# A change to a kernel

A Trainium2 kernel in Tile for eight cores. Each change is traced through the code before it is run; then its result is given, and at the end why.

## The inputs

From the reference program:

~~~python
kernel_name = 'mk_adaln_d1_jaxref_r8_6dfbe1'
~~~

The reference program's inputs, by name, type and shape, before any split over the cores:

~~~text
L0_attn_x: bfloat16 [4, 512, 128]
L0_attn_Wqkv: bfloat16 [384, 128]
L0_attn_bqkv: bfloat16 [384]
L0_attn_gq: bfloat16 [128]
L0_attn_gk: bfloat16 [128]
L0_attn_Wout: bfloat16 [128, 128]
L0_attn_bout: bfloat16 [128]
L0_attn_gout: bfloat16 [128]
L0_ffn_w_router: bfloat16 [8, 128]
L0_ffn_w_gate: bfloat16 [8, 256, 128]
L0_ffn_w_up: bfloat16 [8, 256, 128]
L0_ffn_w_down: bfloat16 [8, 128, 256]
L0_ffn_ln_gamma: bfloat16 [128]
L0_ffn_ln_beta: bfloat16 [128]
L0_c: bfloat16 [4, 128]
L0_wmod: bfloat16 [128, 768]
~~~

## The kernel

This version passes the check below. Lines that stand in the diff are not repeated here, as marked.

~~~python
import numpy as np
import concourse.bass as bass
from concourse import mybir
from concourse.libnrt import (
    PhysicalAddress,
    get_dma_mask_from_physical,
    logical_to_physical_core_id,
)
from concourse.masks import make_identity
F32 = mybir.dt.float32
BF16 = mybir.dt.bfloat16
ACT = mybir.ActivationFunctionType
ALU = mybir.AluOpType
P = 128
GROUPS = [list(range(8))]
NW = (4, 2, 2, 3, 4)
def input_shard_spec():
    return {
        "L0_attn_x": (("core_a", "core_b"), None, None),
        "L0_c": (("core_a", "core_b"), None),
    }
def _const_pack():
    eye = np.eye(P, dtype=np.float32)
    swap = np.roll(eye, 64, axis=1)
    kd_head = (np.arange(P) % 64) // 4
    vd_head = np.arange(P) // 8
    mask = (kd_head[:, None] == vd_head[None, :]).astype(np.float32)
    mask16 = (kd_head[:, None] == np.arange(16)[None, :]).astype(np.float32)
    return np.concatenate([eye, swap, 0.5 * eye, mask, mask16], axis=1)
def _rope():
    inv = 1.0 / (10000.0 ** (np.arange(0, 8, 2, dtype=np.float32) / 8.0))
    f = np.outer(np.arange(512, dtype=np.float32), inv).astype(np.float32)
# ... lines 33 to 47 stand in the diff
    def as_row(ap):
        return ap.rearrange("(o d) -> o d", o=1)
    def as_col(ap):
        return ap.rearrange("(p o) -> p o", o=1)
    with (
        tc.sbuf_pool(name="sb", bufs=1) as sb,
        tc.sbuf_pool(name="wk", bufs=3) as wk,
# ... lines 55 to 62 stand in the diff
            psml = p1.tile([P, 512], F32, tag="sml", name="psml")
            pdm = p1.tile([P, 512], F32, tag="dm", name="pdm")
            used = [0]
            def small(w, name):
                used[0] += w
                return psml[:, used[0] - w : used[0]]
            xs = t_([P, 4, P], BF16, "xs")
            ccol = t_([P, 1], BF16, "ccol")
            wmod = t_([P, 768], BF16, "wmod")
            wq = t_([P, 3, P], BF16, "wq")
            ident = t_([P, P], BF16, "ident")
            cp = t_([P, 528], BF16, "cp")
            eyeswap, ihalf = cp[:, 0:256], cp[:, 256:384]
            mask, mask16 = cp[:, 384:512], cp[:, 512:528]
            bv = t_([1, P], BF16, "bv")
            cols = t_([P, 4], BF16, "cols")
            gob = t_([P, 2], BF16, "gob")
            bo = t_([1, P], BF16, "bo")
            gbt = t_([P, 2, P], BF16, "gbt")
            wo = t_([P, 2, P], BF16, "wo")
            wr = t_([8, P], BF16, "wr")
            ropek = t_([P, 2, 2, 256], BF16, "ropek")
            ropeq = t_([P, 2, 256], BF16, "ropeq")
            x_o = t_([P, 2, P], BF16, "x_o")
            wgT = t_([P, 1, 2048], BF16, "wgT")
            wuT = t_([P, 1, 2048], BF16, "wuT")
            wdT = t_([P, 2, 1024], BF16, "wdT")
            epsc = t_([P, 5], F32, "epsc")
            V.memset(epsc[:, 0:1], 1e-5)
            zt = t_([P, 512], BF16, "zt")
            V.memset(zt[:], 0.0)
            V.memset(epsc[:, 1:2], 1.1920929e-07)
            V.memset(epsc[:, 2:3], 1.1920929e-07 * 1e-12)
            V.memset(epsc[:, 3:4], float(np.exp(-1.0)))
# ... lines 97 to 135 stand in the diff
            def rsqrt(out, in_, scale, eps):
                n = in_.shape[-1]
                sd = wk.tile([P, 4], F32, name="sd")
                S.activation(sd[:, 0:n], in_, ACT.Sqrt, scale=scale, bias=eps)
                return lambda: V.reciprocal(out, sd[:, 0:n])
            keep_warm(4)
            halfp = T.partition_id() % 2
            keep_warm(NW[0])
            sw = t_([P, 2], F32, "sw")
            sc32 = t_([P, 1], F32, "sc32")
            sc2 = t_([P, 2], BF16, "sc2")
# ... lines 147 to 159 stand in the diff
            xn = t_([P, 4, P], BF16, "xn")
            hT = t_([P, 4, P], BF16, "hT")
            def norm(i):
                V.tensor_scalar(xn[:, i, :], xs[:, i, :], mv[:, i, 0:1], rs[:, i : i + 1], op0=ALU.subtract, op1=ALU.mult)
            for i in (0, 1):
                V.bn_stats(st[:, i, :], xs[:, i, :])
# ... lines 166 to 246 stand in the diff
            sqq = t_([P, 256], BF16, "sqq")
            prod = t_([P, 2, 2, 256], BF16, "prod")
# ... lines 249 to 285 stand in the diff
                G.tensor_scalar(w[1][:, 0:n], ab, 0.5, None, op0=ALU.max)
                G.tensor_tensor(out, w[0][:, 0:n], w[1][:, 0:n], op=ALU.mult)
            gac = t_([P, 3], F32, "gac")
            gates(gac[:, 0:1], ga_, gaa[:], 1)
            G.tensor_tensor(gac[:, 1:2], gac[:, 0:1], gob[:, 0:1], op=ALU.mult)
            G.tensor_tensor(gac[:, 2:3], gac[:, 1:2], gob[:, 1:2], op=ALU.mult)
            gbc = t_([P, 1], BF16, "gbc")
            G.tensor_copy(gbc[:], gac[:, 2:3])
# ... lines 294 to 301 stand in the diff
            pkv = A([P, 129], F32, "pkv")
            for i in range(4):
                T.matmul(pkv[:], lhsT=kf[:, i, :], rhs=v1[:, i, :], start=(i == 0), stop=(i == 3))
            kvm = t_([P, 144], BF16, "kvm")
# ... lines 306 to 343 stand in the diff
            V.reciprocal(rden[:], den[:])
            at = t_([P, 2, P], BF16, "at")
            atT = t_([P, 256], BF16, "atT")
            paT = [A([P, P], BF16, f"paT{i}") for i in range(2)]
            po = [A([P, 256], F32, f"po{i}") for i in range(2)]
            for i in range(2):
                V.tensor_tensor(at[:, i, :].rearrange("p (h e) -> p h e", h=16), pden[:, i, 0:128].rearrange("p (h e) -> p h e", h=16), rden[:, i, :].unsqueeze(2).to_broadcast([P, 16, 8]), op=ALU.mult)
# ... lines 351 to 357 stand in the diff
            V.tensor_copy(atT[:, 128:256], paT[1][:])
            so = t_([P, 2], F32, "so")
            junk = t_([P, P], BF16, "junk")
            rro = t_([P, 2], F32, "rro")
            x2 = t_([P, 2, P], F32, "x2")
            st2 = t_([P, 2, 6], F32, "st2")
            mv2 = t_([P, 2, 2], F32, "mv2")
            rs2 = t_([P, 2], F32, "rs2")
            xh = t_([P, 2, P], BF16, "xh")
            h2T = t_([P, 2, P], BF16, "h2T")
            x2b = t_([P, 2, P], F32, "x2b")
            lg = t_([P, 2, 8], F32, "lg")
            mx = t_([P, 2, 8], F32, "mx")
            sm = t_([P, 2, 1], F32, "sm")
            z = t_([P, 2, 8], F32, "z")
            th = t_([P, 2, 8], F32, "th")
            ge = t_([P, 2, 8], F32, "ge")
            rw = t_([P, 2, 8], BF16, "rw")
            ro = []
            for i in range(2):
                T.matmul(po[i][:], lhsT=atT[:, i * 128 : i * 128 + 128], rhs=woT[:], start=False, stop=True)
            for i in range(2):
# ... lines 380 to 392 stand in the diff
            G.tensor_copy(woR[:, 0, :], rt[:, 1, :])
            G.tensor_tensor(woR[:, 1, :], rt[:, 1, :], woR[:, 0, :], op=ALU.subtract)
            ppr = small(16, "ppr")
            for i in range(2):
                for k in range(2):
                    T.matmul(ppr[:, 8 * i : 8 * i + 8], lhsT=atT[:, i * 128 : i * 128 + 128], rhs=woR[:, k, :], start=(k == 0), stop=(k == 1))
            gbr = t_([P, P], F32, "gbr")
            gates(gbr[:], gr[:], gm[:], P)
            gbg = t_([P, P], F32, "gbg")
# ... lines 402 to 456 stand in the diff
                    T.matmul(prw[:, k, :], lhsT=rw[:, i, 4 * s + k : 4 * s + k + 1].to_broadcast([P, P]), rhs=ihalf, start=True, stop=True)
            def scale(i, s, a, b):
                rwb = wk.tile([P, 4, P], BF16, name="rwb")
                S.activation(rwb[:, a:b, :], prws[i, s][:, a:b, :], ACT.Copy)
                for k in range(a, b, 2):
                    G.tensor_tensor(xsc[:, i, 4 * s + k : 4 * s + k + 2, :], h2T[:, i : i + 1, :].to_broadcast([P, 2, P]), rwb[:, k : k + 2, :], op=ALU.mult)
            def scale_v(i):
                V.tensor_tensor(xsc[:, i, 0:2, :], h2T[:, i : i + 1, :].to_broadcast([P, 2, P]), prws[i, 0][:, 0:2, :], op=ALU.mult)
            def up(u):
                i, q = u // 4, u % 4
                pu_ = A([P, 4, P], F32, "pu_")
                for j in range(4):
                    T.matmul(pu_[:, j, :], lhsT=wuT[:, 0, (4 * q + j) * 128 : (4 * q + j) * 128 + 128], rhs=xsc[:, i, 2 * q + j // 2, :], start=True, stop=True)
                hh = hhs[u] = wk.tile([P, 4, P], BF16, name="hh")
                V.tensor_tensor(hh[:].rearrange("p j c -> p (j c)"), sgs[u][:], pu_[:].rearrange("p j c -> p (j c)"), op=ALU.mult)
            def down(u):
                i, q = u // 4, u % 4
                if q == 0:
                    ys.append(p1.tile([P, P], F32, tag=["dm", "sml"][i], name=f"y{i}"))
                for j in range(4):
                    e, c = 2 * q + j // 2, j % 2
                    T.matmul(ys[i][:], lhsT=hhs[u][:, j, :], rhs=wdT[:, c, e * 128 : e * 128 + 128], start=(q == 0 and j == 0), stop=(q == 3 and j == 3))
# ... lines 479 to 531 stand in the diff
            V.bn_aggr(mvy[:, 1, :], sty[:, 1, :])
# ... lines 533 to 541 stand in the diff
                phys = [logical_to_physical_core_id(base + r, arm.node_id_4, trn_type="TRN2") for r in range(8)]
                me = phys[rank]
# ... lines 544 to 553 stand in the diff
~~~

## The check

Each version is built for the chip and then run in the instruction-level simulator with its race detector on. The run must end, and the outputs must be finite and agree with the reference within bounds. A version can fail by a data race, a semaphore race, a deadlock, NaN or inf, wrong values, a read of memory that it has not written, or a refusal by the build. The simulator fills memory that was never written with NaN and refuses most reads of bytes that still belong to an earlier tile. Tile gives a tile its slot at its first write; tiles of one tag take their slots in the order in which the code first writes them, while other ready work may be reordered; a deadlock over slots is found when the kernel is built. The race detector takes semaphore waits and drains, with what follows from them, as order. Queue order serves between TensorE's matmuls and transposes, except in the row-tile case below; on another engine it does not order a compute instruction's write after an earlier compute instruction's read, whatever the distance. It also counts as data races, when nothing orders them, two engines on one PSUM bank and 32-partition quadrant, reads included; two matmuls from different row tiles of one tiling mode into one bank and quadrant; and two Pool instructions in which different Q7 cores both read or both write the same 16 partitions, the cores being counted from each operand's start partition. A wait on an engine's compute instruction covers its earlier compute instructions. Most reads of SBUF or PSUM bytes last written under another tensor's name are refused, padding included.

## Change 1, to the kernel above

~~~diff
--- before.py
+++ after.py
@@ -33,15 +33,18 @@
     c, s = np.tile(np.cos(f), (1, 32)), np.tile(np.sin(f), (1, 32))
     s[:, 64:] *= -1.0
     t = np.stack([c, s])
-    t = t.reshape(2, 2, P, 2, P).transpose(1, 4, 0, 3, 2)
-    return np.ascontiguousarray(t.reshape(2 * P, 512))
+    k = t.reshape(2, 2, P, 2, P).transpose(1, 4, 0, 3, 2)
+    q = t.reshape(2, 2, 256, P).transpose(1, 3, 0, 2)
+    return np.ascontiguousarray(k.reshape(2 * P, 512)), np.ascontiguousarray(q.reshape(2 * P, 512))
 def kernel(tc, ins, outs):
     import ml_dtypes
     nc = tc.nc
     V, S, T, G, SP = nc.vector, nc.scalar, nc.tensor, nc.gpsimd, nc.sync
     bf = ml_dtypes.bfloat16
     cpack_d = nc.inline_tensor(_const_pack().astype(bf), name="cpack")
-    rope_d = nc.inline_tensor(_rope().astype(bf), name="rope")
+    rope_k, rope_q = _rope()
+    ropek_d = nc.inline_tensor(rope_k.astype(bf), name="rope_k")
+    ropeq_d = nc.inline_tensor(rope_q.astype(bf), name="rope_q")
     x_d, out_d = ins["L0_attn_x"], outs[0]
     wqkv_d = ins["L0_attn_Wqkv"]
     bqkv_d = ins["L0_attn_bqkv"]
@@ -55,8 +58,8 @@
     ):
         def t_(shape, dt, name):
             return sb.tile(shape, dt, name=name)
-        gath = t_([P, 8, 256], BF16, "gath")
-        mine = t_([P, 256], BF16, "mine")
+        gath = nc.dram_tensor("gath", [2, 8, P, P], BF16)
+        mine = [t_([P, P], BF16, f"mine{i}") for i in range(2)]
         with tc.manual_schedule(), tc.psum_pool(name="ps", bufs=6) as ps, tc.psum_pool(name="p1", bufs=1) as p1:
             def A(shape, dt, name):
                 return ps.tile(shape, dt, tag="a", name=name)
@@ -97,39 +100,34 @@
             V.memset(epsc[:, 4:5], -0.5)
             eps_ln, eps_rms, eps_q = epsc[:, 0:1], epsc[:, 1:2], epsc[:, 2:3]
             x_v = x_d[0, :, :].rearrange("(h p t) d -> p h t d", h=2, p=P, t=2)
+            warm = t_([P, 3], F32, "warm")
+            S.activation(warm[:, 0:1], eps_ln, ACT.Sqrt)
             with nc.allow_non_contiguous_dma(reason="small vectors"):
-                for h in range(2):
-                    SP.dma_start(xs[:, 2 * h : 2 * h + 2, :], x_v[:, h, :, :])
-                S.dma_start(ccol[:], as_col(ins["L0_c"][0, :]))
-                G.dma_start(wmod[:], ins["L0_wmod"][:, :])
+                G.dma_start(wmod[:, 0:256], ins["L0_wmod"][:, 0:256])
+                SP.dma_start(xs[:, 0:2, :], x_v[:, 0, :, :])
+                SP.dma_start(ccol[:], as_col(ins["L0_c"][0, :]))
+                SP.dma_start(xs[:, 2:4, :], x_v[:, 1, :, :])
                 SP.dma_start(wq[:], wqkv_d[:, :].rearrange("(j c) d -> c j d", j=3))
-                S.dma_start(cols[:, 0:2], bqkv_d[0:256].rearrange("(j p) -> p j", j=2))
-                S.dma_start(cols[:, 2:3], as_col(ins["L0_attn_gq"][:]))
-                S.dma_start(cols[:, 3:4], as_col(ins["L0_attn_gk"][:]))
+                SP.dma_start(cols[:, 0:2], bqkv_d[0:256].rearrange("(j p) -> p j", j=2))
                 SP.dma_start(cp[:], cpack_d[:, :])
-                SP.dma_start(ropek[:].rearrange("p h s t -> p h (s t)"), rope_d[:, :].rearrange("(h p) n -> p h n", h=2))
+                SP.dma_start(ropek[:].rearrange("p h s t -> p h (s t)"), ropek_d[:, :].rearrange("(h p) n -> p h n", h=2))
                 SP.dma_start(bv[:], as_row(bqkv_d[256:384]))
                 half = SP.partition_id() % 2
-                SP.dma_start(ropeq[:], rope_d[bass.ds(half * 128, 128), :].rearrange("p (s c) -> p s c", s=2))
-                SP.dma_start(x_o[:], x_d[0, bass.ds(half * 256, 256), :].rearrange("(p t) d -> p t d", t=2))
+                SP.dma_start(ropeq[:], ropeq_d[bass.ds(half * 128, 128), :].rearrange("p (s c) -> p s c", s=2))
+                SP.dma_start(x_o[:], x_d[0, bass.ds(half * 256, 256), :].rearrange("(t p) d -> p t d", t=2))
                 SP.dma_start(wo[:, 0, :], ins["L0_attn_Wout"][:, :])
                 SP.dma_start_transpose(wgT[:], ins["L0_ffn_w_gate"][:, :, :].rearrange("e f d -> (e f) d"))
                 SP.dma_start_transpose(wuT[:], ins["L0_ffn_w_up"][:, :, :].rearrange("e f d -> (e f) d"))
                 SP.dma_start_transpose(wdT[:], ins["L0_ffn_w_down"][:, :, :].rearrange("e d f -> (e d) f"))
-            warm = t_([P, 3], F32, "warm")
-            S.activation(warm[:, 0:1], eps_ln, ACT.Sqrt)
             make_identity(nc, ident[:])
-            onesf = t_([P, P], F32, "onesf")
-            V.memset(onesf[:], 1.0)
-            meanf = t_([P, P], F32, "meanf")
-            V.memset(meanf[:], -1.0 / P)
+            onesb = t_([P, P], BF16, "onesb")
+            V.memset(onesb[:], 1.0)
             ones_row = t_([1, P], BF16, "ones_row")
             V.memset(ones_row[:], 1.0)
             ones_col = t_([P, 1], BF16, "ones_col")
             V.memset(ones_col[:], 1.0)
             v1 = t_([P, 4, 129], BF16, "v1")
             V.memset(v1[:, :, 128:129], 1.0)
-            V.memset(gath[:], 0.0)
             def keep_warm(n, w=512):
                 for _ in range(n):
                     T.matmul(pdm[:, 0:w], lhsT=zt[:, 0:128], rhs=zt[:, 0:w], start=True, stop=True)
@@ -147,13 +145,14 @@
             st = t_([P, 4, 6], F32, "st")
             mv = t_([P, 4, 2], F32, "mv")
             rs = t_([P, 4], F32, "rs")
-            cf = t_([P, 1], F32, "cf")
             with nc.allow_non_contiguous_dma(reason="small vectors"):
+                G.dma_start(cols[:, 2:3], as_col(ins["L0_attn_gq"][:]))
+                G.dma_start(cols[:, 3:4], as_col(ins["L0_attn_gk"][:]))
+                G.tensor_tensor(sw[:, 0:1], epsc[:, 3:4], ccol[:], op=ALU.pow)
+                G.dma_start(wmod[:, 256:768], ins["L0_wmod"][:, 256:768])
+                G.dma_start(wr[:], ins["L0_ffn_w_router"][:, :])
                 G.dma_start(gob[:, 0:1], as_col(ins["L0_attn_gout"][:]))
-                G.tensor_copy(cf[:], ccol[:])
-                G.tensor_tensor(sw[:, 0:1], epsc[:, 3:4], cf[:], op=ALU.pow)
                 G.dma_start(gob[:, 1:2], as_col(ins["L0_attn_bout"][:]))
-                G.dma_start(wr[:], ins["L0_ffn_w_router"][:, :])
                 G.dma_start(bo[:], as_row(ins["L0_attn_bout"][:]))
                 for i, n in enumerate(["L0_ffn_ln_gamma", "L0_ffn_ln_beta"]):
                     G.dma_start(gbt[:, i, :], as_row(ins[n][:]).to_broadcast([P, P]))
@@ -166,81 +165,73 @@
             for i in (0, 1):
                 V.bn_aggr(mv[:, i, :], st[:, i, :])
             r01 = rsqrt(rs[:, 0:2], mv[:, 0:2, 1], 1.0, eps_ln)
-            for i in (2, 3):
-                V.bn_stats(st[:, i, :], xs[:, i, :])
+            V.bn_stats(st[:, 2, :], xs[:, 2, :])
+            V.tensor_scalar(sw[:, 1:2], sw[:, 0:1], 1.0, None, op0=ALU.add)
+            V.bn_stats(st[:, 3, :], xs[:, 3, :])
+            V.reciprocal(sw[:, 1:2], sw[:, 1:2])
             r01()
-            for i in (2, 3):
-                V.bn_aggr(mv[:, i, :], st[:, i, :])
+            V.bn_aggr(mv[:, 2, :], st[:, 2, :])
+            V.tensor_tensor(sc32[:], ccol[:], sw[:, 1:2], op=ALU.mult)
+            V.bn_aggr(mv[:, 3, :], st[:, 3, :])
             r23 = rsqrt(rs[:, 2:4], mv[:, 2:4, 1], 1.0, eps_ln)
+            V.tensor_copy(sc2[:, 0:1], sc32[:])
             norm(0)
-            V.tensor_scalar(sw[:, 1:2], sw[:, 0:1], 1.0, None, op0=ALU.add)
+            V.tensor_tensor(sc2[:, 1:2], sc32[:], sc2[:, 0:1], op=ALU.subtract)
             norm(1)
-            V.reciprocal(sw[:, 1:2], sw[:, 1:2])
             r23()
-            V.tensor_tensor(sc32[:], cf[:], sw[:, 1:2], op=ALU.mult)
             norm(2)
-            V.tensor_copy(sc2[:, 0:1], sc32[:])
             norm(3)
-            V.tensor_tensor(sc2[:, 1:2], sc32[:], sc2[:, 0:1], op=ALU.subtract)
             wT = t_([P, 384], BF16, "wT")
             pw = A([P, 384], F32, "pw")
+            ptr = [A([P, 2, P], BF16, f"ptr{h}") for h in range(2)]
+            def modcol(dst, blk, one=False):
+                for k in range(2):
+                    T.matmul(dst, lhsT=wmod[:, blk * 128 : blk * 128 + 128], rhs=sc2[:, k : k + 1], start=(k == 0), stop=(k == 1 and not one))
+                if one:
+                    T.matmul(dst, lhsT=ones_row[:], rhs=ones_row[0:1, 0:1], start=False, stop=True)
+            def flip(i):
+                T.transpose(ptr[i // 2][:, i % 2, :], xn[:, i, :], ident[:])
             ev, od = ident[:, bass.ds(0, 64, step=2)], ident[:, bass.ds(1, 64, step=2)]
             for j in range(2):
                 for b, m in enumerate([ev, od]):
                     T.matmul(pw[:, j * 128 + b * 64 : j * 128 + b * 64 + 64], lhsT=wq[:, j, :], rhs=m, start=True, stop=True)
             T.matmul(pw[:, 256:384], lhsT=wq[:, 2, :], rhs=ident[:], start=True, stop=True)
-            ptr = [A([P, 2, P], BF16, f"ptr{h}") for h in range(2)]
+            pm = small(5, "pm")
+            modcol(pm[:, 0:1], 0)
+            modcol(pm[:, 1:2], 1, True)
+            for i in range(4):
+                flip(i)
+            mcol = t_([P, 5], F32, "mcol")
+            S.activation(wT[:], pw[:], ACT.Copy)
+            S.activation(mcol[:, 0:2], pm[:, 0:2], ACT.Copy)
+            sa, ca1, sb_, cb1, ga_ = (mcol[:, i : i + 1] for i in range(5))
             pc = small(4, "pc")
             T.matmul(pc[0:64, 0:4], lhsT=ev, rhs=cols[:], start=True, stop=True)
             T.matmul(pc[64:128, 0:4], lhsT=od, rhs=cols[:], start=True, stop=True)
-            pwr = small(8, "pwr")
-            T.matmul(pwr[:, 0:8], lhsT=wr[:], rhs=ident[0:8, 0:8], start=True, stop=True)
-            S.activation(wT[:], pw[:], ACT.Copy)
+            S.activation(hT[:, 0:2, :], ptr[0][:], ACT.Identity, bias=sa, scale=ca1)
+            V.tensor_scalar(hT[:, 2:4, :], ptr[1][:], ca1, sa, op0=ALU.mult, op1=ALU.add)
             qc = t_([P, 4], F32, "qc")
             S.activation(qc[:], pc[:, 0:4], ACT.Copy)
             bq_, bk_, gq_, gk_ = (qc[:, i : i + 1] for i in range(4))
-            wrs = t_([P, 8], F32, "wrs")
-            S.activation(wrs[:], pwr[:, 0:8], ACT.Copy)
             Dk = t_([P, 2, P], BF16, "Dk")
             Dq = t_([P, 2, P], BF16, "Dq")
             Df = lambda D: D[:].rearrange("p s c -> p (s c)")
-            def flip(i):
-                T.transpose(ptr[i // 2][:, i % 2, :], xn[:, i, :], ident[:])
-            flip(0)
-            flip(1)
-            flip(2)
-            flip(3)
-            pm = small(5, "pm")
-            for j, blk in enumerate([0, 1, 3, 4, 2]):
-                for k in range(2):
-                    T.matmul(pm[:, j : j + 1], lhsT=wmod[:, blk * 128 : blk * 128 + 128], rhs=sc2[:, k : k + 1], start=(k == 0), stop=(k == 1))
-            pg = A([P, P], F32, "pg")
-            for k in range(2):
-                T.matmul(pg[:], lhsT=sc2[:, k : k + 1].to_broadcast([P, P]), rhs=wmod[:, 640:768], start=(k == 0), stop=(k == 1))
-            mcol = t_([P, 5], F32, "mcol")
-            mc1 = t_([P, 5], F32, "mc1")
-            S.activation(mcol[:], pm[:, 0:5], ACT.Copy)
-            S.activation(mc1[:], pm[:, 0:5], ACT.Identity, bias=onesf[:, 0:1])
-            gaa = t_([P, 1], F32, "gaa")
-            S.activation(gaa[:], pm[:, 4:5], ACT.Abs, scale=2.0)
-            sa, ca1, sb_, cb1, ga_ = mcol[:, 0:1], mc1[:, 1:2], mcol[:, 2:3], mc1[:, 3:4], mcol[:, 4:5]
-            S.activation(hT[:, 0:2, :], ptr[0][:], ACT.Identity, bias=sa, scale=ca1)
-            V.tensor_scalar(hT[:, 2:4, :], ptr[1][:], ca1, sa, op0=ALU.mult, op1=ALU.add)
             V.tensor_scalar(Df(Dk), eyeswap, gk_, None, op0=ALU.mult)
+            V.tensor_scalar(Df(Dq), eyeswap, gq_, None, op0=ALU.mult)
             pk = [A([P, 256], F32, f"pk{h}") for h in range(2)]
             pvv = A([P, 4, P], F32, "pvv")
             T.matmul(pvv[:], lhsT=ones_row[:], rhs=bv[:].unsqueeze(1).to_broadcast([1, 4, P]), start=True, stop=False)
-            gr = t_([P, P], F32, "gr")
-            gm = t_([P, P], F32, "gm")
-            S.activation(gr[:], pg[:], ACT.Copy)
-            S.activation(gm[:], pg[:], ACT.Abs, scale=2.0)
             hTf = hT[:].rearrange("p i c -> p (i c)")
             for h in range(2):
                 T.matmul(pk[h][:], lhsT=wT[:, 128:256], rhs=hTf[:, h * 256 : h * 256 + 256], start=True, stop=True)
             pq = A([P, 256], F32, "pq")
-            T.matmul(pq[:], lhsT=wT[:, 0:128], rhs=hTf[:, bass.ds(halfp * 256, 256)], start=True, stop=True)
+            T.matmul(pq[:], lhsT=wT[:, 0:128], rhs=hTf[:, bass.ds(halfp * 256, 256)].rearrange("p (b t a) -> p t a b", b=2, t=2), start=True, stop=True)
             for i in range(4):
                 T.matmul(pvv[:, i, :], lhsT=hT[:, i, :], rhs=wT[:, 256:384], start=False, stop=(i == 3))
+            for j, blk in enumerate([3, 4, 2]):
+                modcol(pm[:, 2 + j : 3 + j], blk, j == 1)
+            pwr = small(8, "pwr")
+            T.matmul(pwr[:, 0:8], lhsT=wr[:], rhs=ident[0:8, 0:8], start=True, stop=True)
             ke = t_([P, 2, 256], BF16, "ke")
             qe = t_([P, 256], BF16, "qe")
             sqk = t_([P, 2, 256], BF16, "sqk")
@@ -249,37 +240,47 @@
             prodq = t_([P, 2, 256], BF16, "prodq")
             kf = t_([P, 4, P], BF16, "kf")
             rk = t_([P, 4], F32, "rk")
+            gaa = t_([P, 1], F32, "gaa")
+            wrs = t_([P, 8], F32, "wrs")
+            gr = t_([P, P], F32, "gr")
+            gm = t_([P, P], F32, "gm")
             S.activation(ke[:, 0, :], pk[0][:], ACT.Identity, bias=bk_)
             V.tensor_scalar(ke[:, 1, :], pk[1][:], bk_, None, op0=ALU.add)
             for h in range(2):
                 S.activation(sqk[:, h, :], ke[:, h, :], ACT.Square)
+            S.activation(mcol[:, 2:5], pm[:, 2:5], ACT.Copy)
+            S.activation(gaa[:], pm[:, 4:5], ACT.Abs, scale=2.0)
+            S.activation(wrs[:], pwr[:, 0:8], ACT.Copy)
             for h in range(2):
                 V.tensor_tensor(prod[:, h, :, :], ke[:, h : h + 1, :].to_broadcast([P, 2, 256]), ropek[:, h, :, :], op=ALU.mult)
             V.tensor_scalar(qe[:], pq[:], bq_, None, op0=ALU.add)
-            V.tensor_scalar(Df(Dq), eyeswap, gq_, None, op0=ALU.mult)
             V.tensor_tensor(prodq[:], qe[:].unsqueeze(1).to_broadcast([P, 2, 256]), ropeq[:], op=ALU.mult)
             kr = [A([P, 2, P], F32, f"kr{h}") for h in range(2)]
             pssk = small(4, "pssk")
-            rks = []
-            for h in range(2):
+            def rotate(h):
                 for t in range(2):
                     for s in range(2):
                         T.matmul(kr[h][:, t, :], lhsT=prod[:, h, s, t * 128 : t * 128 + 128], rhs=Dk[:, s, :], start=(s == 0), stop=(s == 1))
-                for t in range(2):
-                    T.matmul(pssk[:, 2 * h + t : 2 * h + t + 1], lhsT=sqk[:, h, t * 128 : t * 128 + 128], rhs=ones_col[:], start=True, stop=True)
-                rks.append(rsqrt(rk[:, 2 * h : 2 * h + 2], pssk[:, 2 * h : 2 * h + 2], 1.0 / 128, eps_rms))
-                S.activation(v1[:, 2 * h : 2 * h + 2, 0:128], pvv[:, 2 * h : 2 * h + 2, :], ACT.Copy)
+            rotate(0)
+            for i in range(4):
+                T.matmul(pssk[:, i : i + 1], lhsT=sqk[:, i // 2, (i % 2) * 128 : (i % 2) * 128 + 128], rhs=ones_col[:], start=True, stop=True)
+            rotate(1)
+            S.activation(v1[:, 0:2, 0:128], pvv[:, 0:2, :], ACT.Copy)
+            rks = rsqrt(rk[:], pssk[:, 0:4], 1.0 / 128, eps_rms)
+            S.activation(v1[:, 2:4, 0:128], pvv[:, 2:4, :], ACT.Copy)
+            pg = A([P, P], F32, "pg")
+            for k in range(2):
+                T.matmul(pg[:], lhsT=sc2[:, k : k + 1].to_broadcast([P, P]), rhs=wmod[:, 640:768], start=(k == 0), stop=(k == 1))
             pqr = A([P, 256], F32, "pqr")
             for s in range(2):
                 T.matmul(pqr[:], lhsT=Dq[:, s, :], rhs=prodq[:, s, :], start=(s == 0), stop=(s == 1))
-            rks[0]()
-            V.tensor_scalar(kf[:, 0, :], kr[0][:, 0, :], 0.0, rk[:, 0:1], op0=ALU.max, op1=ALU.mult)
-            rks[1]()
-            S.activation(kf[:, 1, :], kr[0][:, 1, :], ACT.Relu, scale=rk[:, 1:2])
-            V.tensor_scalar(kf[:, 2, :], kr[1][:, 0, :], 0.0, rk[:, 2:3], op0=ALU.max, op1=ALU.mult)
-            S.activation(kf[:, 3, :], kr[1][:, 1, :], ACT.Relu, scale=rk[:, 3:4])
+            rks()
+            for i in range(1, 4):
+                V.tensor_scalar(kf[:, i, :], kr[i // 2][:, i % 2, :], 0.0, rk[:, i : i + 1], op0=ALU.max, op1=ALU.mult)
+            S.activation(kf[:, 0, :], kr[0][:, 0, :], ACT.Relu, scale=rk[:, 0:1])
+            V.tensor_tensor(sqq[:], qe[:], qe[:], op=ALU.mult)
             qfT = t_([P, 256], BF16, "qfT")
-            V.tensor_scalar(qfT[:], pqr[:], 0.0, None, op0=ALU.max)
+            S.activation(qfT[:], pqr[:], ACT.Relu)
             def gates(out, g, ab, n):
                 w = [wk.tile([P, P], F32, name=f"gw{k}") for k in range(2)]
                 G.tensor_scalar(w[0][:, 0:n], g, 0.0, -0.5, op0=ALU.is_ge, op1=ALU.add)
@@ -294,8 +295,11 @@
             wrf = t_([P, 2, 8], F32, "wrf")
             G.tensor_scalar(wrf[:, 0, :], wrs[:], cb1, None, op0=ALU.mult)
             G.tensor_scalar(wrf[:, 1, :], wrs[:], sb_, None, op0=ALU.mult)
+            wfh = t_([P, 2, 16], BF16, "wfh")
+            wff = wrf[:].rearrange("p a b -> p (a b)")
+            G.tensor_copy(wfh[:, 0, :], wff)
+            G.tensor_tensor(wfh[:, 1, :], wff, wfh[:, 0, :], op=ALU.subtract)
             G.tensor_scalar(wo[:, 1, :], wo[:, 0, :], gac[:, 1:2], None, op0=ALU.mult)
-            G.tensor_tensor(sqq[:], qe[:], qe[:], op=ALU.mult)
             pxo = A([P, 256], BF16, "pxo")
             for i in range(2):
                 T.transpose(pxo[:, i * 128 : i * 128 + 128], x_o[:, i, :], ident[:])
@@ -306,38 +310,42 @@
             V.tensor_scalar(kvm[:, 128:144], mask16, pkv[:, 128:129], None, op0=ALU.mult)
             V.tensor_tensor(kvm[:, 0:128], pkv[:, 0:128], mask, op=ALU.mult)
             pwo = A([P, 256], F32, "pwo")
-            for b in range(2):
-                T.matmul(pwo[:, b * 128 : b * 128 + 128], lhsT=wo[:, b, :], rhs=ident[:], start=True, stop=True)
+            T.matmul(pwo[:, 0:128], lhsT=wo[:, 0, :], rhs=ident[:], start=True, stop=True)
             pss = small(2, "pss")
             for i in range(2):
                 T.matmul(pss[:, i : i + 1], lhsT=sqq[:, i * 128 : i * 128 + 128], rhs=ones_col[:], start=True, stop=True)
-            pct = small(16, "pct")
-            T.matmul(pct[:, 0:8], lhsT=meanf[:], rhs=wrf[:, 0, :], start=True, stop=True)
-            T.matmul(pct[:, 8:16], lhsT=onesf[:], rhs=wrf[:, 1, :], start=True, stop=True)
+            eq = t_([P, 2], F32, "eq")
+            S.activation(eq[:], pss[:, 0:2], ACT.Sqrt, scale=1e-12 / 128, bias=eps_q)
+            xoT = t_([P, 256], BF16, "xoT")
+            S.activation(xoT[:], pxo[:], ACT.Copy)
+            gr = t_([P, P], F32, "gr")
+            gm = t_([P, P], F32, "gm")
+            S.activation(gr[:], pg[:], ACT.Copy)
+            S.activation(gm[:], pg[:], ACT.Abs, scale=2.0)
+            keep_warm(NW[1], 128)
+            pden = A([P, 2, 144], F32, "pden")
+            for i in range(2):
+                T.matmul(pden[:, i, :], lhsT=qfT[:, i * 128 : i * 128 + 128], rhs=kvm[:], start=True, stop=True)
+            T.matmul(pwo[:, 128:256], lhsT=wo[:, 1, :], rhs=ident[:], start=True, stop=True)
             pbo = small(128, "pbo")
             T.matmul(pbo[0:1, :], lhsT=gbc[:], rhs=ident[:], start=True, stop=True)
-            eq = t_([P, 2], F32, "eq")
-            S.activation(eq[:], pss[:, 0:2], ACT.Sqrt, scale=1e-12 / 128, bias=eps_q)
-            cc1 = t_([P, 2, 8], F32, "cc1")
-            S.activation(cc1[:].rearrange("p a b -> p (a b)"), pct[:, 0:16], ACT.Copy)
+            pct = small(16, "pct")
+            for k in range(2):
+                T.matmul(pct[:, 0:16], lhsT=onesb[:], rhs=wfh[:, k, :], start=(k == 0), stop=(k == 1))
             bor = t_([1, P], BF16, "bor")
             S.activation(bor[:], pbo[0:1, :], ACT.Copy)
             woT = t_([P, 256], BF16, "woT")
             S.activation(woT[:], pwo[:], ACT.Copy)
-            xoT = t_([P, 256], BF16, "xoT")
-            S.activation(xoT[:], pxo[:], ACT.Copy)
-            keep_warm(NW[1], 256)
-            pden = A([P, 2, 144], F32, "pden")
-            for i in range(2):
-                T.matmul(pden[:, i, :], lhsT=qfT[:, i * 128 : i * 128 + 128], rhs=kvm[:], start=True, stop=True)
+            cc1 = t_([P, 2, 8], F32, "cc1")
+            S.activation(cc1[:, 0, :], pct[:, 0:8], ACT.Copy, scale=-1.0 / 128)
+            S.activation(cc1[:, 1, :], pct[:, 8:16], ACT.Copy)
             wrc = t_([P, 3, 8], F32, "wrc")
             G.tensor_tensor(wrc[:, 0, :], cc1[:, 0, :], wrf[:, 0, :], op=ALU.add)
-            G.tensor_scalar(wrc[:, 1, :], wrc[:, 0, :], gac[:, 1:2], None, op0=ALU.mult)
-            G.tensor_scalar(wrc[:, 2, :], wrc[:, 0, :], gac[:, 2:3], None, op0=ALU.mult)
-            wrh = t_([P, 2, 8], BF16, "wrh")
-            wrl = t_([P, 2, 8], BF16, "wrl")
-            G.tensor_copy(wrh[:], wrc[:, 0:2, :])
-            G.tensor_tensor(wrl[:], wrc[:, 0:2, :], wrh[:], op=ALU.subtract)
+            G.tensor_tensor(wrc[:, 1:3, :], wrc[:, 0:1, :].to_broadcast([P, 2, 8]), gac[:, 1:3].unsqueeze(2).to_broadcast([P, 2, 8]), op=ALU.mult)
+            wrh = t_([P, 3, 8], BF16, "wrh")
+            wrl = t_([P, 3, 8], BF16, "wrl")
+            G.tensor_copy(wrh[:], wrc[:])
+            G.tensor_tensor(wrl[:], wrc[:], wrh[:], op=ALU.subtract)
             den = t_([P, 2, 16], F32, "den")
             V.tensor_tensor(den[:], pden[:, :, 128:144], eq[:].unsqueeze(2).to_broadcast([P, 2, 16]), op=ALU.add)
             rden = t_([P, 2, 16], F32, "rden")
@@ -351,7 +359,7 @@
             for i in range(2):
                 T.matmul(po[i][:, 0:128], lhsT=ones_row[:], rhs=bo[:], start=True, stop=False)
                 T.matmul(po[i][:, 128:256], lhsT=ones_row[:], rhs=bor[:], start=False, stop=False)
-            keep_warm(NW[2], 256)
+            keep_warm(NW[2], 128)
             for i in range(2):
                 T.transpose(paT[i][:], at[:, i, :], ident[:])
             S.activation(atT[:, 0:128], paT[0][:], ACT.Copy)
@@ -380,13 +388,14 @@
                 S.activation(junk[:], po[i][:, 0:128], ACT.Square, accum_out=so[:, i : i + 1])
                 ro.append(rsqrt(rro[:, i : i + 1], so[:, i : i + 1], 1.0 / 128, eps_rms))
             pc2 = small(32, "pc2")
-            T.matmul(pc2[:, 0:8], lhsT=onesf[:], rhs=wrc[:, 2, :], start=True, stop=True)
+            T.matmul(pc2[:, 0:8], lhsT=onesb[:], rhs=wrh[:, 2, :], start=True, stop=False)
+            T.matmul(pc2[:, 0:8], lhsT=onesb[:], rhs=wrl[:, 2, :], start=False, stop=True)
             T.matmul(pc2[:, 8:16], lhsT=wo[:, 0, :], rhs=wrh[:, 1, :], start=True, stop=False)
             T.matmul(pc2[:, 8:16], lhsT=wo[:, 0, :], rhs=wrl[:, 1, :], start=False, stop=True)
             for i in range(2):
                 T.matmul(pc2[:, 16 + 8 * i : 24 + 8 * i], lhsT=xoT[:, i * 128 : i * 128 + 128], rhs=wrh[:, 0, :], start=True, stop=False)
                 T.matmul(pc2[:, 16 + 8 * i : 24 + 8 * i], lhsT=xoT[:, i * 128 : i * 128 + 128], rhs=wrl[:, 0, :], start=False, stop=True)
-            keep_warm(NW[3], 512)
+            keep_warm(NW[3], 128)
             rt = t_([P, 4, 8], F32, "rt")
             S.activation(rt[:].rearrange("p a b -> p (a b)"), pc2, ACT.Copy)
             woR = t_([P, 2, 8], BF16, "woR")
@@ -402,55 +411,68 @@
             G.tensor_tensor(gbg[:], gbr[:], gbt[:, 0, :], op=ALU.mult)
             gbb = t_([P, P], F32, "gbb")
             G.tensor_tensor(gbb[:], gbr[:], gbt[:, 1, :], op=ALU.mult)
-            keep_warm(NW[4], 512)
-            r2 = []
+            keep_warm(NW[4], 128)
             def resid(i):
                 V.scalar_tensor_tensor(x2[:, i, :], po[i][:, 128:256], rro[:, i : i + 1], x_o[:, i, :], op0=ALU.mult, op1=ALU.add)
             def normed(i):
                 V.tensor_scalar(xh[:, i, :], x2[:, i, :], mv2[:, i, 0:1], rs2[:, i : i + 1], op0=ALU.subtract, op1=ALU.mult)
+            def logit_a(i):
+                V.scalar_tensor_tensor(lg[:, i, :], lg[:, i, :], rro[:, i : i + 1], rt[:, 2 + i, :], op0=ALU.mult, op1=ALU.add)
+            def logit_b(i):
+                V.scalar_tensor_tensor(lg[:, i, :], lg[:, i, :], rs2[:, i : i + 1], cc1[:, 1, :], op0=ALU.mult, op1=ALU.add)
+            def modulated(i):
+                V.tensor_scalar(h2T[:, i, :], ptr2[i][:], cb1, sb_, op0=ALU.mult, op1=ALU.add)
+            def middle(i):
+                V.tensor_scalar(sm[:, i, :], mx[:, i, 0:1], mx[:, i, 1:2], -0.5, op0=ALU.add, op1=ALU.mult)
+                V.tensor_scalar(ge[:, i, :], lg[:, i, :], mx[:, i, 1:2], None, op0=ALU.is_ge)
+            def tanh(i):
+                S.activation(th[:, i, :], lg[:, i, :], ACT.Tanh, bias=sm[:, i, :])
+            def weight(i):
+                V.scalar_tensor_tensor(rw[:, i, :], th[:, i, :], 1.0, ge[:, i, :], op0=ALU.add, op1=ALU.mult)
             ro[0]()
             resid(0)
             ro[1]()
             V.bn_stats(st2[:, 0, :], x2[:, 0, :])
+            V.tensor_tensor(lg[:], ppr[:, 0:16].rearrange("p (i e) -> p i e", i=2), rt[:, 0:1, :].to_broadcast([P, 2, 8]), op=ALU.add)
+            V.bn_aggr(mv2[:, 0, :], st2[:, 0, :])
+            r20 = rsqrt(rs2[:, 0:1], mv2[:, 0, 1:2], 1.0, eps_ln)
+            S.activation(warm[:, 1:2], mv2[:, 0, 1:2], ACT.Silu)
             resid(1)
-            V.bn_aggr(mv2[:, 0, :], st2[:, 0, :])
-            r2.append(rsqrt(rs2[:, 0:1], mv2[:, 0, 1:2], 1.0, eps_ln))
+            logit_a(0)
+            r20()
             V.bn_stats(st2[:, 1, :], x2[:, 1, :])
-            V.tensor_tensor(lg[:], ppr[:, 0:16].rearrange("p (i e) -> p i e", i=2), rt[:, 0:1, :].to_broadcast([P, 2, 8]), op=ALU.add)
+            normed(0)
+            logit_b(0)
+            ptr2 = [A([P, P], BF16, f"ptr2{i}") for i in range(2)]
+            T.transpose(ptr2[0][:], xh[:, 0, :], ident[:])
             V.bn_aggr(mv2[:, 1, :], st2[:, 1, :])
-            r2.append(rsqrt(rs2[:, 1:2], mv2[:, 1, 1:2], 1.0, eps_ln))
-            S.activation(warm[:, 1:2], mv2[:, 1, 1:2], ACT.Silu)
-            r2[0]()
-            V.scalar_tensor_tensor(lg[:, 0, :], lg[:, 0, :], rro[:, 0:1], rt[:, 2, :], op0=ALU.mult, op1=ALU.add)
-            normed(0)
-            r2[1]()
-            V.scalar_tensor_tensor(lg[:, 1, :], lg[:, 1, :], rro[:, 1:2], rt[:, 3, :], op0=ALU.mult, op1=ALU.add)
+            ve = t_([P, 1], F32, "ve")
+            G.tensor_scalar(ve[:], mv2[:, 1, 1:2], 1e-5, None, op0=ALU.add)
+            G.tensor_tensor(rs2[:, 1:2], ve[:], epsc[:, 4:5], op=ALU.pow)
+            V.max(mx[:, 0, :], lg[:, 0, :])
+            modulated(0)
+            middle(0)
+            tanh(0)
+            logit_a(1)
+            weight(0)
             normed(1)
-            ptr2 = [A([P, P], BF16, f"ptr2{i}") for i in range(2)]
-            for i in range(2):
-                T.transpose(ptr2[i][:], xh[:, i, :], ident[:])
-            V.scalar_tensor_tensor(lg[:, 0, :], lg[:, 0, :], rs2[:, 0:1], cc1[:, 1, :], op0=ALU.mult, op1=ALU.add)
-            V.tensor_scalar(h2T[:, 0, :], ptr2[0][:], cb1, sb_, op0=ALU.mult, op1=ALU.add)
-            V.scalar_tensor_tensor(lg[:, 1, :], lg[:, 1, :], rs2[:, 1:2], cc1[:, 1, :], op0=ALU.mult, op1=ALU.add)
-            V.max(mx[:, 0, :], lg[:, 0, :])
-            V.tensor_scalar(h2T[:, 1, :], ptr2[1][:], cb1, sb_, op0=ALU.mult, op1=ALU.add)
-            V.max(mx[:, 1, :], lg[:, 1, :])
-            G.tensor_copy(gath[:, 0, 0:16], x2[:, 0, 0:16])
+            logit_b(1)
+            T.transpose(ptr2[1][:], xh[:, 1, :], ident[:])
+            SP.dma_start(gath[0, 0, 0:1, 0:8], xh[0:1, 0, 0:8])
             for i in range(2):
                 G.tensor_tensor(x2b[:, i, :], x2[:, i, :], gbb[:], op=ALU.add)
-            V.tensor_tensor(sm[:], mx[:, :, 0:1], mx[:, :, 1:2], op=ALU.add)
-            V.tensor_tensor(ge[:], lg[:], mx[:, :, 1:2].to_broadcast([P, 2, 8]), op=ALU.is_ge)
-            V.scalar_tensor_tensor(z[:], lg[:], 2.0, sm[:].to_broadcast([P, 2, 8]), op0=ALU.mult, op1=ALU.subtract)
             ys = []
             xsc = t_([P, 2, 8, P], BF16, "xsc")
             sgs, prws, hhs = {}, {}, {}
+            pgs, pus = {}, {}
             def gate(u):
                 i, q = u // 4, u % 4
-                pg_ = A([P, 4, P], F32, "pg_")
+                pgs[u] = A([P, 4, P], F32, "pg_")
                 for j in range(4):
-                    T.matmul(pg_[:, j, :], lhsT=wgT[:, 0, (4 * q + j) * 128 : (4 * q + j) * 128 + 128], rhs=h2T[:, i, :], start=True, stop=True)
-                sg = sgs[u] = t_([P, 512], BF16, f"sg{u}")
-                S.activation(sg[:], pg_[:], ACT.Silu)
+                    T.matmul(pgs[u][:, j, :], lhsT=wgT[:, 0, (4 * q + j) * 128 : (4 * q + j) * 128 + 128], rhs=h2T[:, i, :], start=True, stop=True)
+            def silu(u):
+                sgs[u] = t_([P, 512], BF16, f"sg{u}")
+                S.activation(sgs[u][:], pgs[u][:], ACT.Silu)
             def spread(i, s):
                 prw = prws[i, s] = A([P, 4, P], F32, "prw")
                 for k in range(4):
@@ -479,53 +501,60 @@
             sty = t_([P, 2, 6], F32, "sty")
             mvy = t_([P, 2, 2], F32, "mvy")
             yg = t_([P, 2, P], F32, "yg")
-            yf = t_([P, P], F32, "yf")
             sdy = t_([P, 2], F32, "sdy")
             rry = t_([P, 2], F32, "rry")
             nmy = t_([P, 1], F32, "nmy")
-            gate(0)
-            gate(1)
-            S.activation(th[:], z[:], ACT.Tanh, scale=0.5)
-            V.scalar_tensor_tensor(rw[:], th[:], 1.0, ge[:], op0=ALU.add, op1=ALU.mult)
+            for u in range(4):
+                gate(u)
+            silu(0)
             spread(0, 0)
             scale_v(0)
+            V.max(mx[:, 1, :], lg[:, 1, :])
+            modulated(1)
+            middle(1)
+            spread(0, 1)
             scale(0, 0, 2, 4)
-            gate(2)
-            spread(0, 1)
+            silu(1)
             scale(0, 1, 0, 4)
-            gate(3)
             up(0)
             gate(4)
+            silu(2)
+            tanh(1)
+            weight(1)
+            silu(3)
             up(1)
-            down(0)
             spread(1, 0)
             scale(1, 0, 0, 4)
+            down(0)
             up(2)
+            gate(5)
+            silu(4)
+            up(3)
+            spread(1, 1)
+            silu(5)
+            scale(1, 1, 0, 4)
             down(1)
-            gate(5)
-            spread(1, 1)
-            scale(1, 1, 0, 4)
-            up(3)
+            gate(6)
+            silu(6)
+            up(4)
             down(2)
-            gate(6)
-            up(4)
+            up(5)
+            gate(7)
+            silu(7)
+            S.activation(warm[:, 2:3], sgs[7][:, 0:1], ACT.Sqrt, scale=0.0, bias=eps_ln)
             down(3)
-            S.activation(yf[:], ys[0][:], ACT.Copy)
-            gate(7)
-            up(5)
-            V.bn_stats(sty[:, 0, :], yf[:])
+            up(6)
+            V.bn_stats(sty[:, 0, :], ys[0][:])
             V.bn_aggr(mvy[:, 0, :], sty[:, 0, :])
             G.tensor_scalar(sdy[:, 0:1], mvy[:, 0, 1:2], 1e-5, None, op0=ALU.add)
             G.tensor_tensor(rry[:, 0:1], sdy[:, 0:1], epsc[:, 4:5], op=ALU.pow)
             G.tensor_scalar(nmy[:], mvy[:, 0, 0:1], rry[:, 0:1], -1.0, op0=ALU.mult, op1=ALU.mult)
-            S.activation(warm[:, 2:3], sgs[7][:, 0:1], ACT.Sqrt, scale=0.0, bias=eps_ln)
-            S.activation(yg[:, 0, :], yf[:], ACT.Identity, scale=rry[:, 0:1], bias=nmy[:])
+            S.activation(yg[:, 0, :], ys[0][:], ACT.Identity, scale=rry[:, 0:1], bias=nmy[:])
             G.tensor_tensor(yg[:, 0, :], yg[:, 0, :], gbg[:], op=ALU.mult)
-            G.tensor_tensor(mine[:, 0:128], yg[:, 0, :], x2b[:, 0, :], op=ALU.add)
+            G.tensor_tensor(mine[0][:], yg[:, 0, :], x2b[:, 0, :], op=ALU.add)
             down(4)
-            up(6)
+            up(7)
             down(5)
-            up(7)
             down(6)
             down(7)
             V.bn_stats(sty[:, 1, :], ys[1][:])
@@ -533,9 +562,8 @@
             S.activation(sdy[:, 1:2], mvy[:, 1, 1:2], ACT.Sqrt, bias=eps_ln)
             V.scalar_tensor_tensor(yg[:, 1, :], ys[1][:], mvy[:, 1, 0:1], gbg[:], op0=ALU.subtract, op1=ALU.mult)
             V.reciprocal(rry[:, 1:2], sdy[:, 1:2])
-            V.scalar_tensor_tensor(mine[:, 128:256], yg[:, 1, :], rry[:, 1:2], x2b[:, 1, :], op0=ALU.mult, op1=ALU.add)
-        with tc.collective(replica_groups=GROUPS, shared_outs=[gath[:]], sems=1) as cc:
-            (recv,) = cc.sems
+            V.scalar_tensor_tensor(mine[1][:], yg[:, 1, :], rry[:, 1:2], x2b[:, 1, :], op0=ALU.mult, op1=ALU.add)
+        with tc.collective(replica_groups=GROUPS, shared_outs=[gath[:]], sems=2) as cc:
             for arm in tc.SwitchCoreId([mybir.EngineType.Pool], n=512):
                 rank = arm.logical % 8
                 base = arm.logical - rank
@@ -544,10 +572,14 @@
                 if rank == 0:
                     cc.wait_entry_barrier(synchronizes=[gath[:]])
                     total = sum(bin(get_dma_mask_from_physical(p, me)).count("1") for p in phys[1:])
-                    cc.wait_inc(recv, total, acquire=[gath[:]])
+                    for i in range(2):
+                        cc.wait_inc(cc.sems[i], total, acquire=[gath[i, 1:8]])
                 else:
                     pa = PhysicalAddress.from_phys(phys[0])
-                    cc.remote_dma(gath[:, rank, :], mine[:], remote_sem=recv, pid=pa.pnc, routing_id=pa.rid, dma_engine_mask=get_dma_mask_from_physical(me, phys[0]))
-        o_v = out_d[:, :, :].rearrange("b (h p t) d -> p (b h) (t d)", h=2, p=P, t=2)
-        SP.dma_start(o_v[:, 0, :], mine[:])
-        SP.dma_start(o_v[:, 1:8, :], gath[:, 1:8, :])
+                    for i in range(2):
+                        cc.remote_dma(gath[i, rank], mine[i][:], remote_sem=cc.sems[i], pid=pa.pnc, routing_id=pa.rid, dma_engine_mask=get_dma_mask_from_physical(me, phys[0]))
+        o_v = out_d[:, :, :].rearrange("b (h t p) d -> t (b h) p d", h=2, p=P, t=2)
+        for i in range(2):
+            SP.dma_start(o_v[i, 0], mine[i][:])
+        for i in range(2):
+            SP.dma_start(o_v[i, 1:8], gath[i, 1:8])
~~~

### Trace

1. The hunks, in order.
- Rope: `_rope` returns a key table and a query table, with two inline tensors.
- `gath` moves from an SBUF tile to DRAM `[2, 8, P, P]`. `mine` becomes two `[P, P]` tiles.
- Loads: reordered, `wmod` split, some moved from S to SP or G, `x_o` viewed `(t p)`. `onesf`, `meanf` and `memset(gath)` go; `onesb` comes.
- `cf` is dropped; `ccol` is used directly.
- Modulation: `modcol` with an added 1, `pm` filled in two parts, `pq` rhs reordered.
- Middle: new places for `pg`, `pwr`, `sqq`; `qfT` now on S; one `rks`; `gr` and `gm` made twice; `wfh`, three-row `wrh`/`wrl`.
- Router and FFN: per-half helpers, `gate` split from `silu`, new order of `up`, `down`, `spread`.
- Tail: two semaphores, two remote DMAs per sending rank, four output DMAs.

2. Do query tokens, query rope and residual rows agree? A half of `hTf` has column 128·b + 64·t + a, holding token 2·(64t+a) + b. The view `"p (b t a) -> p t a b"` emits index 128t + 2a + b, which is that token number: first trip 0 to 0, column 128 to index 1, last 255 to 255. The q table is `reshape(2, 2, 256, P).transpose(1, 3, 0, 2)`, rows h·128+d, columns s·256+token. `x_o` holds token t·128+p. The output view `"b (h t p) d -> t (b h) p d"` stores the same. The keys keep (t, p) order in both `hT` and `ropek`. Values agree.

3. Is that rhs legal? It has 256 columns in bf16, three free dims of steps 64, 1, 128, all inside one partition row. The output is 256 fp32, half a bank. Its shape differs from `[P, 256]` in rank. `S.activation(sg[:], pg_[:], ...)` shows only that activation tolerates such a difference; for matmul the printed lines leave a small doubt.

4. Does `modcol` break accumulation in `psml`? Each `start=True` clears bits over the bank, but the groups run one after another on TensorE: k=0, k=1, then `ones_row` with `start=False`. No group in that bank is open across another. `pc2`, `pct`, `pbo` and `ppr` are also consecutive groups. The `ones_row` matmul has K=1 and its neighbours K=128, so they are not two row tiles of one tiling mode. The widths sum to 5+4+8+4+2+128+16+32+16 = 215 of 512. Blocks `[3, 4, 2]` land in columns 2, 3, 4, matching `sb_, cb1, ga_`, with 1 added to column 3 only. This closes.

5. Is a bank of `psml` read by S while TensorE writes it? `S.activation(mcol[:, 0:2], pm[:, 0:2])` precedes the `pc` matmuls in code, and all are slices of one tile, so the dependency tracking by bank orders them. Closed.

6. Can the six "a" slots deadlock? The first writes are pw, ptr0, ptr1, pvv, pk0, pk1, then pq, which takes pw's slot after `wT`. kr0 and kr1 take the ptr slots after `hT`. pg, pqr and pxo take those of pk0, pk1, pq after `ke` and `qe`. pkv takes pvv's after `v1`. pwo and pden take kr0 and kr1 after `kf`. po0, po1, paT0, paT1 take those freed by `qfT`, `kvm`, `xoT`, `gr`/`gm`. No release needs a later TensorE instruction.

7. In the FFN: ptr2[0], ptr2[1], pg0 to pg3 make exactly six, once `resid` and the squares free po. prw00 takes ptr2[0]'s slot after `modulated(0)`. prw01 takes one from `silu(0)` or `modulated(1)`; the latter sits on V behind `scale_v(0)`, which needs only prw00. `gate(4)` can take pg1's slot after `silu(1)`. prw10 needs `weight(1)`, behind `tanh(1)` on S and `hh` 0 on V, both fed by earlier matmuls. No cycle.

8. `hh` has three buffers: hh3 needs `down(0)`, issued before `up(3)`; hh4 needs `down(1)`, before `up(4)`; hh5 `down(2)`; hh6 `down(3)`; hh7 `down(4)`, before `up(7)`. `rwb` four needs only Pool's reads of the first. y0 and y1 take "dm" and "sml" after the last `keep_warm` and the `ppr` read. Closed.

9. Is each new read preceded by its write in code? `up(u)` follows `silu(u)` for all u: 0, 3, 7 checked. `gate(4)` follows `modulated(1)`; `spread(1, 0)` follows `weight(1)`; `up(1)` follows `scale(0, 0, 2, 4)`, which reads only the `rwb` slices it wrote. `warm[:, 2:3]` reads `sgs[7]` after `silu(7)`. `z` and the first `gr`, `gm` are never written, so they never take a slot; the second `gr`, `gm` do. Closed.

10. Values in the router: `sm` = -(m1+m2)/2 as bias with tanh(lg+sm) equals the old tanh(0.5·(2lg-m1-m2)). `pct` is summed from high and low bf16 parts, and `scale=-1.0 / 128` replaces `meanf`. `wrc[:, 1:3]` multiplies by `gac[:, 1:3]` as before. `rs2[:, 1:2]` is (var+1e-5)^-0.5. No G operand is in PSUM; DMAs touch only SBUF and DRAM.

11. Semaphores: each of seven senders issues one DMA on `cc.sems[0]` and one on `cc.sems[1]`. Each semaphore therefore gets the old `total`, and each wait acquires its own `gath[i, 1:8]`. No wait mixes increments. The early write `gath[0, 0, 0:1, 0:8]` hits slot 0, which no remote or output DMA touches.

12. With `memset(gath)` gone, who writes `gath[i, 1:8]`? On rank 0, the seven senders, before the acquired waits. On ranks 1 to 7 nobody does, yet `SP.dma_start(o_v[i, 1:8], gath[i, 1:8])` runs there too. It copies unwritten DRAM into those cores' outputs. The passing kernel left zeros there, which would disagree with the reference, so those parts of those outputs cannot be among the values compared. Whether the plain DRAM copy is itself refused, or its NaN counted, is not settled by printed lines. No arithmetic uses those bytes.

13. Weighing: schedule, slots, banks, token order and semaphores close. The riskiest new access is the DRAM read of step 12; for rank 0 it closes at `cc.wait_inc(cc.sems[i], total, acquire=[gath[i, 1:8]])`, and for the others only because their gathered rows are not compared. If it counts after all, the failure would be NaN or an unwritten read. The forecast leans to a pass, with that doubt kept.

Verdict before the run: it passes the check (chance of passing: 64 in 100).

### Result

The version produced NaN or inf.

~~~text
concourse.bass_interp.WorkerFailure: Worker process crashed during simulation: 8 (exit code 1)
Worker 8 raised bass_rust.NonfiniteError: gath has 114688 nan elements, 100%
~~~

## Trying a fix

Step 12 found this. 114688 is 7·128·128, exactly one `gath[i, 1:8]`, and 100% NaN means that no row of it was written. Worker 8 is therefore likely one of the ranks without arrivals. A repair must restore the zeros that the removed `V.memset(gath[:], 0.0)` supplied.

~~~diff
--- before.py
+++ after.py
@@ -120,4 +120,7 @@
                 SP.dma_start_transpose(wuT[:], ins["L0_ffn_w_up"][:, :, :].rearrange("e f d -> (e f) d"))
                 SP.dma_start_transpose(wdT[:], ins["L0_ffn_w_down"][:, :, :].rearrange("e d f -> (e d) f"))
+                for i in range(2):
+                    for lo, hi in ((1, 4), (4, 8)):
+                        SP.dma_start(gath[i, lo:hi].rearrange("r p d -> p r d"), zt[:, 0 : (hi - lo) * 128].rearrange("p (r d) -> p r d", r=hi - lo))
             make_identity(nc, ident[:])
             onesb = t_([P, P], BF16, "onesb")
~~~

The four DMAs write rows 1 to 3 and 4 to 7 of both halves, 384 and 512 columns of the zeroed `zt`, so every byte of each `gath[i, 1:8]` is finite on every rank. No slot is added. On rank 0 the fills must precede the remote writes. A value fault on rank 0 may still be hidden. Chance of passing: 82 in 100.

The patched version passed the check.

The run confirms that filling rows 1 to 7 of both halves lets the version end with finite, agreeing outputs; it was not run on a chip. The patch cures the undefined read. It puts back the initial fill that the change had dropped, now as four SP DMAs into DRAM, and leaves the rest of the change as it is. "A repair must restore the zeros" is too strong: the check asks only for finite data in rows that are not compared. The pass does not show which order `wait_entry_barrier` alone supplies.

## Why change 1 failed

The check decides this: never-written memory holds NaN, and a version fails by NaN or by a read of memory that it has not written. Before the change `V.memset(gath[:], 0.0)` protected the copy to the output on the ranks that receive nothing. After it, `SP.dma_start(o_v[i, 1:8], gath[i, 1:8])` on those ranks reads rows that no instruction has written.

On a chip only the checker objects: no printed arithmetic uses those rows, and the passing kernels put mere zeros there.

The trace in hindsight. Step 12 reached the place and the lines, then left it open: "Whether the plain DRAM copy is itself refused, or its NaN counted, is not settled by printed lines." It was settled by the check, which states the NaN fill and demands finite outputs apart from agreement with the reference.

The step rightly reasoned that the passing kernel's zeros were not compared, but that does not show that NaN is allowed there. Zeros are finite, so the memset met a demand that its removal broke.

Step 13 drew the wrong conclusion by saying the rows close "only because their gathered rows are not compared", and so ranked a certain NaN below a pass. Step 3's doubt over operand rank did not come true: the patched version keeps that matmul and passed. The recount of step 4, 215 columns, and the `hh` order of step 8 hold.

To carry over. When a change drops the initial fill of a gather buffer, check on every core, not only the receiver, who writes each slot before the copy to the output. Rows that are not compared must still be finite in this check.
